# A change to a kernel

A Trainium2 kernel in Tile. Each change is traced through the code before it is run; then its result is given, and at the end why.

## The inputs

The reference program's inputs, by name, type and shape:

~~~text
x: float32 [625, 1024]
src: int32 [20000]
dst: int32 [20000]
edge_type_2: int32 [20000]
L0_gnn_ln_weight: float32 [1024]
L0_gnn_W_rel: float32 [2, 1024, 286]
L0_gnn_W_root: float32 [1024, 286]
L0_gnn_conv_bias: float32 [286]
L0_gnn_wo_weight: float32 [286, 1024]
L0_ffn_rW: float32 [1024, 8]
L0_ffn_rb: float32 [8]
L0_ffn_W1: float32 [8, 1024, 256]
L0_ffn_b1: float32 [8, 256]
L0_ffn_W2: float32 [8, 256, 1024]
L0_ffn_b2: float32 [8, 1024]
L0_ffn_sW1: float32 [2, 1024, 256]
L0_ffn_sb1: float32 [2, 256]
L0_ffn_sW2: float32 [2, 256, 1024]
L0_ffn_sb2: float32 [2, 1024]
~~~

## The kernel

This version passes the check below. Parts that the changes do not touch are left out, as marked.

~~~python
from contextlib import ExitStack
import concourse.bass as bass
import concourse.tile as tile
from concourse import mybir
from concourse._compat import with_exitstack
from concourse.masks import make_identity
F32 = mybir.dt.float32
F16 = mybir.dt.float16
BF16 = mybir.dt.bfloat16
I32 = mybir.dt.int32
I16 = mybir.dt.int16
AF = mybir.ActivationFunctionType
ALU = mybir.AluOpType
AX = mybir.AxisListType
N = 625
D = 1024
E = 20000
R = 2
F = 286
H = 256
NE = 8
NS = 2
TP = 125
NT = N // TP
KD = D // 128
EP = 125
EC = E // EP
WD = 64
NW = 10
ND = NW * WD
SH = 313
PACK = 4096
ROUND = 1.5 * 2.0**23
SLACK = 384
BAND = [
# ... lines 36 to 38 left out
QC = 32
NJ = 14
NM = 5
FK = 96
NFK = 3
HK = H // 128
LN_EPS = 1e-5
T5_EPS = 1e-6
# ... lines 47 to 70 left out
):
    nc = tc.nc
    const = ctx.enter_context(tc.tile_pool(name="const", bufs=1))
    big = ctx.enter_context(tc.tile_pool(name="big", bufs=1))
    small = ctx.enter_context(tc.tile_pool(name="small", bufs=3))
    rows = ctx.enter_context(tc.tile_pool(name="rows", bufs=3))
    wts = ctx.enter_context(tc.tile_pool(name="wts", bufs=2))
    psum = ctx.enter_context(tc.tile_pool(name="psum", bufs=1, space=bass.MemoryType.PSUM))
    def ps_acc(name):
        return psum.tile([128, 512], F32, tag="acc", name=name, bufs=5)
    def ps_mm(name):
        return psum.tile([128, 512], F32, tag="mm", name=name, bufs=3)
    def bcast_rows(v, parts):
        return bass.AP(tensor=v.tensor, offset=v.offset, ap=[[0, parts], [1, v.shape[0]]])
    src_i = const.tile([EP, EC], I32, name="src_i")
    dst_i = const.tile([EP, EC], I32, name="dst_i")
    ety_i = const.tile([EP, EC], I32, name="ety_i")
# ... lines 88 to 90 left out
    xh = big.tile([TP, NT, D], F32, name="xh")
    for t in range(NT):
        nc.sync.dma_start(xh[:, t, :], x[t * TP : (t + 1) * TP, :])
    NV = KD + (NS + NE) * HK
    vec = const.tile([NV, 128], F32, name="vec")
# ... lines 96 to 98 left out
    cb = const.tile([TP, F], F32, name="cb")
    nc.scalar.dma_start(cb, bcast_rows(conv_bias, TP))
    rb_t = const.tile([TP, NE], F32, name="rb_t")
    nc.scalar.dma_start(rb_t, bcast_rows(rb, TP))
    b2x = const.tile([NS + NE, D], F32, name="b2x")
    nc.scalar.dma_start(b2x[:NS], sb2)
    nc.scalar.dma_start(b2x[NS:], b2)
    rw_t = const.tile([128, KD, NE], F32, name="rw_t")
    nc.scalar.dma_start(rw_t, rW.rearrange("(k p) e -> p k e", p=128))
    gnn = ExitStack()
    gbig = gnn.enter_context(tc.tile_pool(name="gbig", bufs=1))
    oneh = gnn.enter_context(tc.tile_pool(name="oneh", bufs=5))
    grow = gnn.enter_context(tc.tile_pool(name="grow", bufs=2))
    wg = gbig.tile([128, KD, R + 1, F], F32, name="wg")
# ... lines 113 to 115 left out
    wo_t = gbig.tile([FK, NFK, D], F32, name="wo_t")
    FL = F - 2 * FK
# ... lines 118 to 121 left out
    def load_expert(i):
        w1 = wts.tile([128, KD, H], F32, tag="w1", name=f"w1_{i}")
        w2 = wts.tile([128, HK, D], F32, tag="w2", name=f"w2_{i}")
        nc.sync.dma_start(w1, experts[i][0].rearrange("(k p) h -> p k h", p=128))
        nc.sync.dma_start(w2, experts[i][1].rearrange("(k p) d -> p k d", p=128))
        loaded[i] = (w1, w2)
    KEYS = R * N
    iota = const.tile([128, KEYS], F16, name="iota")
    nc.gpsimd.iota(iota, pattern=[[1, KEYS]], base=0, channel_multiplier=0,
                   allow_small_or_imprecise_dtypes=True)
    ident = const.tile([128, 128], F32, name="ident")
    make_identity(nc, ident)
    lower = const.tile([TP, NE, NE], F32, name="lower")
# ... lines 135 to 137 left out
    srcf = const.tile([EP, EC], F32, name="srcf")
    nc.vector.tensor_copy(srcf, src_i)
    key = const.tile([EP, EC], F32, name="key")
    nc.vector.scalar_tensor_tensor(key, ety_i, float(N), dst_i, op0=ALU.mult, op1=ALU.add)
    def rsqrt(v, scale, eps, name):
        c = small.tile([TP, 4], F32, tag="rsq", name=name)
        nc.vector.tensor_scalar(c[:, 0:1], v, scale, eps, op0=ALU.mult, op1=ALU.add)
        nc.scalar.activation(c[:, 1:2], c[:, 0:1], AF.Sqrt)
        nc.vector.reciprocal(c[:, 2:3], c[:, 1:2])
        nc.vector.scalar_tensor_tensor(c[:, 3:4], c[:, 2:3], c[:, 0:1], c[:, 2:3],
                                       op0=ALU.mult, op1=ALU.mult)
        nc.vector.tensor_scalar(c[:, 3:4], c[:, 3:4], -0.5, 1.5, op0=ALU.mult, op1=ALU.add)
        r = small.tile([TP, 1], F32, tag="rsqo", name=name + "o")
        nc.vector.tensor_mul(r, c[:, 2:3], c[:, 3:4])
        return r
    def layernorm(row, h, name):
        st = small.tile([TP, 2, 6], F32, tag="st", name=name + "s")
        for s in range(2):
            nc.vector.bn_stats(st[:, s, :], row[:, s * 512 : (s + 1) * 512])
        mv = small.tile([TP, 2], F32, tag="mv", name=name + "m")
        nc.vector.bn_aggr(mv, st.rearrange("p a b -> p (a b)"))
        rstd = rsqrt(mv[:, 1:2], 1.0, LN_EPS, name + "r")
        nc.vector.tensor_scalar(h, row, mv[:, 0:1], rstd, op0=ALU.subtract, op1=ALU.mult)
    vT = const.tile([128, NV], F32, name="vT")
    def transpose_vec():
        p = ps_mm("p_vec")
        nc.tensor.transpose(p[:, :NV], vec, ident[:NV, :NV])
        nc.vector.tensor_copy(vT, p[:, :NV])
    hns = {}
    def norms(t):
        h = rows.tile([TP, D], F32, tag="h", name=f"h_{t}")
        layernorm(xh[:, t, :], h, f"ln1_{t}")
        hn = grow.tile([TP, D], F32, tag="hn", name=f"hn_{t}", bufs=1)
        ss = small.tile([TP, 1], F32, tag="ss", name=f"ss_{t}")
        nc.scalar.activation(hn, h, AF.Square, accum_out=ss)
        r2 = rsqrt(ss, 1.0 / D, T5_EPS, f"t5_{t}")
        nc.scalar.activation(hn, h, AF.Copy, scale=r2)
        nc.vector.tensor_add(xh[:, t, :], xh[:, t, :], h)
        hns[t] = hn
    nT = big.tile([128, KD, N], F32, tag="actT", name="nT")
    def to_columns(t, row, colT, scaled):
        for g in range(2):
            p = ps_mm(f"p_t{g}_{t}")
            pv = p[:, : 4 * TP].rearrange("p (k n) -> p k n", k=4)
            for k in range(4):
                at = (4 * g + k) * 128
                nc.tensor.transpose(pv[:, k, :], row[:, at : at + 128], ident[:TP, :TP])
            o = colT[:, 4 * g : 4 * g + 4, t * TP : (t + 1) * TP]
            if scaled:
                w = vT[:, 4 * g : 4 * g + 4][:, :, None].to_broadcast([128, 4, TP])
                nc.vector.tensor_mul(o, pv, w)
            else:
                nc.scalar.copy(o, pv)
    CT = gbig.tile([128, NM, KEYS], F32, name="CT")
    PASSES = [(0, 418), (418, 418), (836, KEYS - 836)]
    def count_pass(i, between):
        c0, cn = PASSES[i]
        accs = [ps_acc(f"cnt_{i}_{m}") for m in range(NM)]
        for c in range(EC):
            oh_s = oneh.tile([EP, NM * 128], F16, tag="oh_s", name=f"ohs_{i}_{c}")
            nc.vector.tensor_scalar(oh_s, iota[:EP, : NM * 128], srcf[:, c : c + 1], None,
                                    op0=ALU.is_equal)
            oh_k = oneh.tile([EP, 418], F16, tag="oh_k", name=f"ohk_{i}_{c}")
# ... lines 201 to 211 left out
    P = gbig.tile([128, NM, R, F + 1], F32, name="P")
    nc.gpsimd.memset(P[:, :, :, F : F + 1], 1.0)
    agg = gbig.tile([TP, NT, F], F32, name="agg")
    rows_of = [min(128, N - 128 * m) for m in range(NM)]
    def project():
        for m in range(NM):
            n = rows_of[m]
            for r in range(R):
                p = ps_mm(f"p_rel_{m}_{r}")
                for k in range(KD):
                    nc.tensor.matmul(p[:n, :F], nT[:, k, m * 128 : m * 128 + n], wg[:, k, r, :],
                                     start=(k == 0), stop=(k == KD - 1))
                nc.scalar.copy(P[:n, m, r, :F], p[:n, :F])
        for d in range(NT):
            p = ps_mm(f"p_root_{d}")
            for k in range(KD):
                nc.tensor.matmul(p[:TP, :F], nT[:, k, d * TP : (d + 1) * TP], wg[:, k, R, :],
                                 start=(k == 0), stop=(k == KD - 1))
            nc.vector.tensor_add(agg[:, d, :], p[:TP, :F], cb)
    def aggregate(d, r):
        p = ps_mm(f"p_agg_{d}_{r}")
        at = r * N + d * TP
        for m in range(NM):
            n = rows_of[m]
            nc.tensor.matmul(p[:TP, : F + 1], CT[:n, m, at : at + TP], P[:n, m, r, :],
                             start=(m == 0), stop=(m == NM - 1))
        inv = small.tile([TP, 2], F32, tag="inv", name=f"inv_{d}_{r}")
        nc.vector.tensor_scalar(inv[:, 0:1], p[:TP, F : F + 1], 1.0, None, op0=ALU.max)
        nc.vector.reciprocal(inv[:, 1:2], inv[:, 0:1])
        nc.vector.scalar_tensor_tensor(agg[:, d, :], p[:TP, :F], inv[:, 1:2], agg[:, d, :],
                                       op0=ALU.mult, op1=ALU.add)
    els = {}
    def elu(d):
        z = agg[:, d, :]
        lo = grow.tile([TP, F], F32, tag="lo", name=f"lo_{d}")
        nc.vector.tensor_scalar(lo, z, 0.0, None, op0=ALU.min)
        nc.scalar.activation(lo, lo, AF.Exp)
        el = grow.tile([TP, NFK * FK], F32, tag="el", name=f"el_{d}", bufs=3)
        nc.vector.memset(el[:, F:], 0.0)
        nc.vector.tensor_scalar(el[:, :F], z, 0.0, None, op0=ALU.max)
        nc.vector.scalar_tensor_tensor(el[:, :F], lo, -1.0, el[:, :F], op0=ALU.add, op1=ALU.add)
        els[d] = el
    h2s = {}
    def output_proj(d):
        p = ps_mm(f"p_elT_{d}")
        pv = p[:FK, : NFK * TP].rearrange("p (k n) -> p k n", k=NFK)
        for k in range(NFK):
            nc.tensor.transpose(pv[:, k, :], els[d][:, k * FK : (k + 1) * FK], ident[:TP, :TP])
        eT = grow.tile([FK, NFK, TP], F32, tag="eT", name=f"eT_{d}")
# ... lines 261 to 269 left out
        h2 = rows.tile([TP, D], F32, tag="h", name=f"h2_{d}")
        layernorm(xh[:, d, :], h2, f"ln2_{d}")
        h2s[d] = h2
    def between0(c):
        t, at = divmod(c, EC // NT)
        if at == 8:
            norms(t)
        if at == 24:
            if t == 0:
                transpose_vec()
            to_columns(t, hns[t], nT, True)
# ... lines 281 to 286 left out
    h2T = big.tile([128, KD, N], F32, tag="actT", name="h2T")
    gates = const.tile([TP, NT, NE], F32, name="gates")
    def gate(d):
        p = ps_mm(f"p_gate_{d}")
        for k in range(KD):
            nc.tensor.matmul(p[:TP, :NE], h2T[:, k, d * TP : (d + 1) * TP], rw_t[:, k, :],
                             start=(k == 0), stop=(k == KD - 1))
        nc.vector.tensor_add(gates[:, d, :], p[:TP, :NE], rb_t)
# ... lines 295 to 303 left out
    hid = ctx.enter_context(tc.tile_pool(name="hid", bufs=2))
    for d in range(NT):
        gate(d)
    w = const.tile([TP, NT, NS + NE], F32, name="w")
    wT = const.tile([NS + NE, N], F32, name="wT")
    def route():
# ... lines 310 to 312 left out
        above = const.tile(full, F32, name="above")
        equal = const.tile(full, F32, name="equal")
# ... lines 315 to 318 left out
        sel = const.tile([TP, NT, NE], F32, name="sel")
        nc.vector.tensor_reduce(sel, above, axis=AX.X, op=ALU.add)
        nc.vector.tensor_scalar(sel, sel, 1.5, None, op0=ALU.is_lt)
        top = const.tile([TP, NT], F32, name="top")
        nc.vector.tensor_reduce(top, gates, axis=AX.X, op=ALU.max)
        ex = const.tile([TP, NT, NE], F32, name="ex")
# ... lines 325 to 328 left out
        tot = const.tile([TP, NT], F32, name="tot")
        nc.vector.tensor_reduce(tot, ex, axis=AX.X, op=ALU.add)
        inv = const.tile([TP, NT], F32, name="tot_inv")
# ... lines 332 to 349 left out
    CUTS = ((0, 313), (313, N))
    def expert_in(i):
        w1, _ = loaded[i]
        hT = hid.tile([128, HK, N], F32, tag="hT", name=f"hT_{i}")
        for t in range(HK):
            b = KD + i * HK + t
            for a, z in CUTS:
                p = ps_mm(f"p_h_{i}_{t}_{a}")
                for k in range(KD):
                    nc.tensor.matmul(p[:, : z - a], w1[:, k, t * 128 : (t + 1) * 128],
                                     h2T[:, k, a:z], start=(k == 0), stop=(k == KD - 1))
                nc.scalar.activation(hT[:, t, a:z], p[:, : z - a], AF.Gelu, bias=vT[:, b : b + 1])
        hTs[i] = hT
# ... lines 363 to 410 left out
):
    nc = tc.nc
    def pool(stack, name, bufs=1, side="left", **kw):
        return stack.enter_context(tc.tile_pool(name=name, bufs=bufs, side=side,
                                                reuse_waits="tile", **kw))
    const = pool(ctx, "const")
    small = pool(ctx, "small", 3)
    psum = ctx.enter_context(tc.tile_pool(name="psum", bufs=1, space=bass.MemoryType.PSUM))
    dram = ctx.enter_context(tc.tile_pool(name="dram", bufs=1, space=bass.MemoryType.DRAM))
    h2d = dram.tile([N, D], F32, name="h2d")
    x1d = dram.tile([N, D], F32, name="x1d")
    ysd = dram.tile([NJ * 128, D], F32, name="ysd")
    def ps_acc(name):
        return psum.tile([128, 512], F32, tag="acc", name=name, bufs=5)
    def ps_mm(name):
        return psum.tile([128, 512], F32, tag="mm", name=name, bufs=3)
    def bcast_rows(v, parts):
        return bass.AP(tensor=v.tensor, offset=v.offset, ap=[[0, parts], [1, v.shape[0]]])
    gnn = ExitStack()
    gbig = pool(gnn, "gbig")
    gsum = pool(gnn, "gsum")
    rows = pool(gnn, "rows", NT)
    grow = pool(gnn, "grow", 2)
# ... lines 434 to 439 left out
    PARTS = (slice(0, 112), slice(112, TP))
    EH = EC // 2
    rows_i = {}
    for name, v, eng in (("dst", dst, nc.sync), ("ety", edge_type, nc.scalar), ("src", src, nc.scalar)):
        ti = fbig.tile([EH, 2 * EP], I32, name=f"{name}_i")
        eng.dma_start(ti, v.rearrange("(c p) -> c p", p=2 * EP))
        rows_i[name] = ti
    xh = gsum.tile([TP, NT, D], F32, name="xh")
    xr = x.rearrange("(t p) d -> p t d", p=TP)
    for ts in (slice(0, 2), slice(2, NT)):
        for r in PARTS:
            nc.sync.dma_start(xh[r, ts, :], xr[r, ts, :])
    wg = fbig.tile([128, KD, R + 1, F], F32, name="wg")
    for r in range(R):
        nc.sync.dma_start(wg[:, :, r, :], W_rel[r].rearrange("(k p) f -> p k f", p=128))
    nc.sync.dma_start(wg[:, :, R, :], W_root.rearrange("(k p) f -> p k f", p=128))
    ident = const.tile([128, 128], F32, name="ident")
    make_identity(nc, ident)
    KEYS = R * ND
    iota = fbig.tile([128, 128], F16, name="iota")
    nc.gpsimd.iota(iota, pattern=[[1, 128]], base=0, channel_multiplier=0,
                   allow_small_or_imprecise_dtypes=True)
    iotk = fbig.tile([128, KEYS], F16, name="iotk")
    nc.gpsimd.iota(iotk, pattern=[[WD, NW], [ND, R], [1, WD]], base=0, channel_multiplier=0,
                   allow_small_or_imprecise_dtypes=True)
    onec = const.tile([128, 1], F32, name="onec")
    nc.vector.memset(onec, 1.0)
    epsc = {}
    for i, eps in enumerate((LN_EPS, T5_EPS)):
        epsc[eps] = const.tile([TP, 1], F32, name=f"eps_{i}")
        nc.vector.memset(epsc[eps], eps)
    NV = KD + (NS + NE) * HK
    vec = fbig.tile([NV, 128], F32, name="vec")
    nc.gpsimd.dma_start(vec[:KD], ln_w.rearrange("(k p) -> k p", p=128))
    nc.gpsimd.dma_start(vec[KD : KD + NS * HK], sb1.rearrange("e (t p) -> (e t) p", p=128))
    nc.gpsimd.dma_start(vec[KD + NS * HK : NV], b1.rearrange("e (t p) -> (e t) p", p=128))
    cb = gbig.tile([TP, F], F32, name="cb")
    nc.gpsimd.dma_start(cb, bcast_rows(conv_bias, TP))
    rb_t = const.tile([128, 1], F32, name="rb_t")
    nc.vector.memset(rb_t, 0.0)
    for i in range(NT - 1):
        nc.gpsimd.dma_start(rb_t[QC * i : QC * i + NE], rb.rearrange("(e o) -> e o", o=1))
    b2x = gbig.tile([3 * QC, D], F32, name="b2x")
    nc.gpsimd.memset(b2x, 0.0)
    for i in range(9):
        at = i // 3 * QC + i % 3 * (NS + NE)
        nc.gpsimd.dma_start(b2x[at : at + NS], sb2)
        nc.gpsimd.dma_start(b2x[at + NS : at + NS + NE], b2)
    b23 = const.tile([3 * QC, D], BF16, name="b23")
    b2h = gbig.tile([3 * QC, D], BF16, name="b2h")
    def bias_parts():
        for j in range(3):
            nc.gpsimd.tensor_copy(b2h, b2x)
            nc.gpsimd.tensor_copy(b23[j * QC : (j + 1) * QC], b2h[j * QC : (j + 1) * QC])
            if j < 2:
                nc.gpsimd.tensor_sub(b2x, b2x, b2h)
    rw_t = const.tile([128, KD, QC], F32, name="rw_t")
    nc.vector.memset(rw_t[:, :, NE:], 0.0)
    nc.gpsimd.dma_start(rw_t[:, :, :NE], rW.rearrange("(k p) e -> p k e", p=128))
    wo_t = gbig.tile([FK, NFK, D], F32, name="wo_t")
    FL = F - 2 * FK
    nc.sync.dma_start(wo_t[:, :2, :], wo[: 2 * FK].rearrange("(t p) m -> p t m", p=FK))
    nc.sync.dma_start(wo_t[:FL, 2, :], wo[2 * FK :])
    SP_, KW_, VV_ = range(3)
    cols = fbig.tile([EP, 3, EC, 2], F16, name="cols")
    def edge_columns():
        rowf = fbig.tile([EH, 2, 2 * EP], F32, name="rowf")
        nc.vector.tensor_copy(rowf[:, 0], rows_i["src"])
        nc.vector.scalar_tensor_tensor(rowf[:, 1], rows_i["ety"], float(ND), rows_i["dst"],
                                       op0=ALU.mult, op1=ALU.add)
        p = ps_mm("p_edge")
        pv = p[:EP, : 2 * EC].rearrange("p (a j c) -> p a j c", a=2, j=2)
        for a in (0, 1):
            for j in range(2):
                nc.tensor.transpose(pv[:, a, j, :], rowf[:, a, j * EP : (j + 1) * EP], ident[:EH, :EH])
        wide = [EP, EH, 2, 2]
        def column(v):
            return v.rearrange("p (c j) b -> p c j b", j=2)
        def pairs(v):
            return v.rearrange("p j c -> p c j")[:, :, :, None].to_broadcast(wide)
        q = fbig.tile([EP, 3, 2, EH], F32, name="q")
        nc.vector.tensor_scalar(q[:, 0], pv[:, 0], -float(TP // 2), 1.0 / TP, op0=ALU.add, op1=ALU.mult)
        nc.vector.tensor_scalar(q[:, 1], q[:, 0], ROUND, -ROUND, op0=ALU.add, op1=ALU.add)
        nc.vector.scalar_tensor_tensor(q[:, 2], q[:, 1], -float(TP), pv[:, 0], op0=ALU.mult, op1=ALU.add)
        nc.vector.tensor_copy(column(cols[:, SP_]), pairs(q[:, 2]))
        nc.vector.tensor_scalar(column(cols[:, VV_].bitcast(I16)), pairs(q[:, 1]), 4096.0, 7168.0,
                                op0=ALU.mult, op1=ALU.add)
        nc.vector.tensor_copy(column(cols[:, KW_]), pairs(pv[:, 1]))
    flagf = const.tile([1, 2], F32, name="flagf")
    deg = const.tile([TP, R * NT], F32, name="deg")
    def check():
        p = ps_mm("p_deg")
        nc.tensor.matmul(p[:1, : R * NT], onec[:TP], deg, start=True, stop=True)
        nc.vector.tensor_reduce(flagf[:, 0:1], p[:1, : R * NT], axis=AX.X, op=ALU.add)
        nc.vector.tensor_scalar(flagf[:, 0:1], flagf[:, 0:1], float(E), None, op0=ALU.not_equal)
    def rsqrt(v, eps, name):
        c = small.tile([TP, 4], F32, tag="rsq", name=name)
        nc.scalar.activation(c[:, 3:4], v, AF.Sqrt, bias=epsc[eps])
        nc.vector.reciprocal(c[:, 0:1], c[:, 3:4])
        nc.vector.scalar_tensor_tensor(c[:, 1:2], v, eps, c[:, 0:1], op0=ALU.add, op1=ALU.mult)
        nc.vector.scalar_tensor_tensor(c[:, 2:3], c[:, 1:2], -0.5, c[:, 0:1],
                                       op0=ALU.mult, op1=ALU.mult)
        r = small.tile([TP, 1], F32, tag="rsqo", name=name + "o")
        nc.vector.scalar_tensor_tensor(r, c[:, 2:3], 1.5, c[:, 0:1], op0=ALU.add, op1=ALU.mult)
        return r
    def layernorm(row, h, name):
        st = small.tile([TP, 2, 6], F32, tag="st", name=name + "s")
        for s in range(2):
            nc.vector.bn_stats(st[:, s, :], row[:, s * 512 : (s + 1) * 512])
        mv = small.tile([TP, 2], F32, tag="mv", name=name + "m")
        nc.vector.bn_aggr(mv, st.rearrange("p a b -> p (a b)"))
        rstd = rsqrt(mv[:, 1:2], LN_EPS, name + "r")
        nc.vector.tensor_scalar(h, row, mv[:, 0:1], rstd, op0=ALU.subtract, op1=ALU.mult)
        return mv[:, 1:2], rstd
    vT = const.tile([128, NV], F32, name="vT")
    def transpose_vec():
        p = ps_mm("p_vec")
        nc.tensor.transpose(p[:, :NV], vec, ident[:NV, :NV])
        nc.vector.tensor_copy(vT, p[:, :NV])
    hs = {}
    r2 = const.tile([TP, 2, NT], F32, name="r2")
    def norms(t):
        h = rows.tile([TP, D], F32, tag="h", name=f"h_{t}")
        var, rstd = layernorm(xh[:, t, :], h, f"ln1_{t}")
        ms = small.tile([TP, 1], F32, tag="ms", name=f"ms_{t}")
        nc.vector.scalar_tensor_tensor(ms, var, rstd, rstd, op0=ALU.mult, op1=ALU.mult)
        r = rsqrt(ms, T5_EPS, f"t5_{t}")
        nc.vector.tensor_copy(r2[:, 0, t : t + 1], r)
        nc.vector.tensor_scalar(r2[:, 1, t : t + 1], r, 16.0 ** -t, None, op0=ALU.mult)
        hs[t] = h
    def add_h(t):
        nc.vector.tensor_add(xh[:, t, :], xh[:, t, :], hs[t])
    nT = fbig.tile([128, KD, N], F32, name="nT")
    def to_columns(t, row, colT, scaled):
        for g in range(2):
            p = ps_mm(f"p_t{g}_{t}")
            pv = p[:, : 4 * TP].rearrange("p (k n) -> p k n", k=4)
            for k in range(4):
                at = (4 * g + k) * 128
                nc.tensor.transpose(pv[:, k, :], row[:, at : at + 128], ident[:TP, :TP])
            o = colT[:, 4 * g : 4 * g + 4, t * TP : (t + 1) * TP]
            if scaled:
                for k in range(4):
                    at = 4 * g + k
                    nc.scalar.activation(o[:, k, :], pv[:, k, :], AF.Copy, scale=vT[:, at : at + 1])
            else:
                nc.scalar.copy(o, pv)
    CT = cbig.tile([TP, NT, KEYS], F32, name="CT")
    mask = const.tile([TP, NT], I32, name="mask")
    for m in range(NT):
        nc.gpsimd.memset(mask[:, m : m + 1], 15 << 4 * m)
    def count_out(w, acc):
        xi = crow.tile([TP, R * WD], I32, tag="xi", name=f"xi_{w}")
        nc.scalar.activation(xi, acc[:TP, : R * WD], AF.Copy, scale=256.0)
        five = [TP, NT, R * WD]
        ct = crow.tile(five, I32, tag="ct", name=f"ct_{w}")
        nc.vector.tensor_tensor(ct, xi[:, None, :].to_broadcast(five),
                                mask[:, :, None].to_broadcast(five), op=ALU.bitwise_and)
        for r in range(R):
            o = CT[:, :, r * ND + w * WD : r * ND + (w + 1) * WD]
            nc.scalar.copy(o, ct[:, :, r * WD : (r + 1) * WD])
    GROUP = 4
    groups = []
    for c in range(EC):
        if groups and len(groups[-1]) < GROUP and BAND[groups[-1][0]] == BAND[c]:
            groups[-1].append(c)
        else:
            groups.append([c])
    def count_windows(between):
        accs = {}
        for cs in groups:
            c0, g = cs[0], len(cs)
            lo, hi = BAND[c0]
            kn = (hi - lo + 1) * 128
            oh_s = oneh.tile([EP, GROUP, 128], F16, tag="oh_s", name=f"ohs_{c0}")
            oh_k = oneh.tile([EP, GROUP, 256], F16, tag="oh_k", name=f"ohk_{c0}")
            def both(what, n):
                return [EP, g, n // 2, 2], cols[:, what, c0 : c0 + g][:, :, None, :].to_broadcast([EP, g, n // 2, 2])
            def halves(v):
                return v.rearrange("p g (a b) -> p g a b", b=2)
            shape, key = both(SP_, 128)
            row = iota[:EP].rearrange("p (a b) -> p a b", b=2)
            os = halves(oh_s[:, :g, :])
            nc.vector.tensor_tensor(os, row[:, None].to_broadcast(shape), key, op=ALU.is_equal)
            nc.vector.tensor_tensor(os, os, both(VV_, 128)[1], op=ALU.mult)
            shape, key = both(KW_, kn)
            row = iotk[:EP, lo * 128 : lo * 128 + kn].rearrange("p (a b) -> p a b", b=2)
            nc.vector.tensor_tensor(halves(oh_k[:, :g, :kn]), row[:, None].to_broadcast(shape), key,
                                    op=ALU.is_equal)
            for i, c in enumerate(cs):
                for w in range(lo, hi + 1):
                    first = c == 0 or BAND[c - 1][1] < w
                    last = c == EC - 1 or BAND[c + 1][0] > w
                    if first:
                        accs[w] = ps_acc(f"cnt_{w}")
                    nc.tensor.matmul(accs[w][:, : R * WD], oh_s[:, i, :],
                                     oh_k[:, i, (w - lo) * 128 : (w - lo + 1) * 128],
                                     start=first, stop=last)
                    if last:
                        count_out(w, accs.pop(w))
                between(c)
    P = cbig.tile([TP, NT, R, F + 1], F32, name="P")
    for m in range(NT):
        nc.gpsimd.memset(P[:, m, :, F : F + 1], 16.0 ** -m)
    agg = gbig.tile([TP, NT, F], F32, name="agg")
    def project(i):
        m, r = divmod(i, R + 1)
        p = ps_acc(f"p_pr_{m}_{r}")
        for k in range(KD):
            nc.tensor.matmul(p[:TP, :F], nT[:, k, m * TP : (m + 1) * TP], wg[:, k, r, :],
                             start=(k == 0), stop=(k == KD - 1))
        if r < R:
            nc.scalar.activation(P[:, m, r, :F], p[:TP, :F], AF.Copy, scale=r2[:, 1, m : m + 1])
        else:
            nc.vector.scalar_tensor_tensor(agg[:, m, :], p[:TP, :F], r2[:, 0, m : m + 1], cb,
                                           op0=ALU.mult, op1=ALU.add)
    def aggregate(d, r):
        p = ps_mm(f"p_agg_{d}_{r}")
        at = r * ND + d * TP
        for m in range(NT):
            nc.tensor.matmul(p[:TP, : F + 1], CT[:, m, at : at + TP], P[:, m, r, :],
                             start=(m == 0), stop=(m == NT - 1))
        nc.scalar.copy(deg[:, R * d + r : R * d + r + 1], p[:TP, F : F + 1])
        inv = small.tile([TP, 2], F32, tag="inv", name=f"inv_{d}_{r}")
        nc.vector.tensor_scalar(inv[:, 0:1], p[:TP, F : F + 1], 1.0, None, op0=ALU.max)
        nc.vector.reciprocal(inv[:, 1:2], inv[:, 0:1])
        nc.vector.scalar_tensor_tensor(agg[:, d, :], p[:TP, :F], inv[:, 1:2], agg[:, d, :],
                                       op0=ALU.mult, op1=ALU.add)
    els = {}
    def elu(d):
        z = agg[:, d, :]
        lo = grow.tile([TP, F], F32, tag="lo", name=f"lo_{d}")
        nc.vector.tensor_scalar(lo, z, 0.0, None, op0=ALU.min)
        nc.scalar.activation(lo, lo, AF.Exp)
        el = grow.tile([TP, NFK * FK], F32, tag="el", name=f"el_{d}", bufs=2)
        nc.vector.memset(el[:, F:], 0.0)
        nc.vector.tensor_scalar(el[:, :F], z, 0.0, None, op0=ALU.max)
        nc.vector.scalar_tensor_tensor(el[:, :F], lo, -1.0, el[:, :F], op0=ALU.add, op1=ALU.add)
        els[d] = el
    eTs = {}
    def elu_columns(d):
        p = ps_mm(f"p_elT_{d}")
        pv = p[:FK, : NFK * TP].rearrange("p (k n) -> p k n", k=NFK)
        for k in range(NFK):
            nc.tensor.transpose(pv[:, k, :], els[d][:, k * FK : (k + 1) * FK], ident[:TP, :TP])
        eT = grow.tile([FK, NFK, TP], F32, tag="eT", name=f"eT_{d}", bufs=NT)
        nc.scalar.copy(eT, pv)
        eTs[d] = eT
    h2s = {}
    def output_proj(d):
        eT = eTs[d]
        for s in range(2):
            at = slice(s * 512, (s + 1) * 512)
            p = ps_acc(f"p_y_{d}_{s}")
            for k in range(NFK):
# ... lines 695 to 697 left out
            nc.vector.tensor_add(xh[:, d, at], xh[:, d, at], p[:TP, :])
        h2 = rows.tile([TP, D], F32, tag="h", name=f"h2_{d}")
        layernorm(xh[:, d, :], h2, f"ln2_{d}")
        h2s[d] = h2
        for g in PARTS:
            at = slice(d * TP + g.start, d * TP + g.stop)
            nc.gpsimd.dma_start(h2d[at, :], h2[g, :])
            nc.gpsimd.dma_start(x1d[at, :], xh[g, d, :])
    edge_columns()
    def between(c):
        t, at = divmod(c, 6)
        if t < NT and at == 0:
            norms(t)
        if t < NT and at == 4:
            if t == 0:
                transpose_vec()
            to_columns(t, hs[t], nT, True)
        t, at = divmod(c - 24, 6)
        if t >= 0 and at == 0 and t < NT * (R + 1):
            project(t)
        t, at = divmod(c - 60, 16)
        if t >= 0 and at == 0 and t < NT:
            add_h(t)
        t, at = divmod(c - 112, 12)
        if t >= 0 and at == 0 and t < NT - 1:
            for r in range(R):
                aggregate(t, r)
            elu(t)
        if t >= 1 and at == 0 and t - 1 < NT - 1:
            elu_columns(t - 1)
# ... lines 728 to 731 left out
    w1a = pool(in_w, "w1a", side="right").tile([128, NE, KD, H], F32, name="w1a")
    def load_w1(es):
        for e in es:
            nc.sync.dma_start(w1a[:, e], W1[e].rearrange("(k p) h -> p k h", p=128))
    load_w1(range(2))
    sh_in = ExitStack()
    for s in range(NT + 2):
        if s == 0:
            for r in range(R):
                aggregate(NT - 1, r)
            elu_columns(NT - 2)
            elu(NT - 1)
            check()
            cnts.close()
            shi = pool(sh_in, "shi", side="right")
            sw1 = shi.tile([128, NS, KD, H], F32, name="sw1")
            for i in range(NS):
                nc.sync.dma_start(sw1[:, i], sW1[i].rearrange("(k p) h -> p k h", p=128))
            load_w1(range(2, NE))
            h2T = shi.tile([128, KD, N], F32, name="h2T")
        if s < NT:
            output_proj(s)
        if s == 0:
            elu_columns(NT - 1)
        if 0 <= s - 2 < NT:
            to_columns(s - 2, h2s[s - 2], h2T, False)
    gnn.close()
    hid = pool(ctx, "hid")
    io = pool(ctx, "io", 3)
    w2a = pool(ctx, "w2a").tile([128, NE, HK, D], F32, name="w2a")
    for e in range(NE):
        nc.sync.dma_start(w2a[:, e], W2[e].rearrange("(k p) d -> p k d", p=128))
    CUTS = ((0, 313), (313, N))
    gT = hid.tile([128, 2, TP], F32, name="gT")
    gates = const.tile([TP, NT, NE], F32, name="gates")
    def gate():
        p = ps_mm("p_gate")
        for ts in (range(NT - 1), range(NT - 1, NT)):
            at = ts[0] // (NT - 1)
            for k in range(KD):
# ... lines 772 to 779 left out
        pv = p[:TP, : NT * QC].rearrange("p (t e) -> p t e", t=NT)
        nc.vector.tensor_copy(gates, pv[:, :, :NE])
    w = const.tile([TP, NT, NS + NE], F32, name="w")
    wT = hid.tile([3 * QC, N], BF16, name="wT")
    sel = const.tile([TP, NT, NE], F16, name="sel")
    wide = [TP, NT, NE]
    def route():
# ... lines 787 to 789 left out
        lower = const.tile([TP, NE, NE], F32, name="lower")
# ... lines 791 to 793 left out
        above = hid.tile(full, F32, name="above")
        equal = hid.tile(full, F32, name="equal")
# ... lines 796 to 799 left out
        cnt = const.tile(wide, F32, name="cnt")
        nc.vector.tensor_reduce(cnt, above, axis=AX.X, op=ALU.add)
        nc.vector.tensor_scalar(sel, cnt, 1.5, None, op0=ALU.is_lt)
        top = const.tile([TP, NT], F32, name="top")
        nc.vector.tensor_reduce(top, gates, axis=AX.X, op=ALU.max)
        ex = const.tile(wide, F32, name="ex")
# ... lines 806 to 808 left out
        tot = const.tile([TP, NT], F32, name="tot")
        nc.vector.tensor_reduce(tot, ex, axis=AX.X, op=ALU.add)
        inv = const.tile([TP, NT], F32, name="tot_inv")
# ... lines 812 to 814 left out
    shT = hid.tile([128, NS, HK, N], F32, name="shT")
    def shared_in(i, t):
        b = KD + i * HK + t
        for a, z in CUTS:
            p = ps_acc(f"p_sh_{i}_{t}_{a}")
            for k in range(KD):
                nc.tensor.matmul(p[:, : z - a], sw1[:, i, k, t * 128 : (t + 1) * 128],
                                 h2T[:, k, a:z], start=(k == 0), stop=(k == KD - 1))
            nc.scalar.activation(shT[:, i, t, a:z], p[:, : z - a], AF.Gelu, bias=vT[:, b : b + 1])
    idx = const.tile([TP, 2, NT], I32, name="idx")
    wab = const.tile([TP, 2, NT], F32, name="wab")
    tok = const.tile([128, NJ], I32, name="tok")
    ej = const.tile([1, NJ], I32, name="ej")
    def slots():
        below = const.tile([TP, TP], F16, name="below")
# ... lines 830 to 832 left out
        ones = const.tile([TP, TP], F16, name="ones")
# ... lines 834 to 846 left out
        ti = const.tile([TP, NE], I32, name="ti")
        nc.vector.tensor_scalar(ti, q[:TP, :NE], 127.0, None, op0=ALU.add)
        nc.vector.tensor_scalar(ti, ti, 7, None, op0=ALU.arith_shift_right)
        sc = const.tile([TP, 4, 2 * NE], F32, name="sc")
# ... lines 851 to 856 left out
        pos = const.tile(wide, F32, name="pos")
        nc.vector.scalar_tensor_tensor(pos, base[:, None, :].to_broadcast(wide), 128.0, rank,
                                       op0=ALU.mult, op1=ALU.add)
        m = const.tile([TP, 2, NT, NE], F32, name="m")
        nc.vector.scalar_tensor_tensor(m[:, 0], pos, -4096.0, sel, op0=ALU.add, op1=ALU.mult)
        nc.vector.tensor_mul(m[:, 1], pos, sel)
        ab = const.tile([TP, 2, NT], F32, name="ab")
# ... lines 864 to 870 left out
        full = const.tile([TP, 2, NT], I32, name="full")
        nc.vector.tensor_copy(full, ab)
        nc.vector.tensor_scalar(idx, ab, float(NJ * 128 - 1), None, op0=ALU.min)
        col = const.tile([TP, 2, NT], I32, name="col")
        nc.vector.tensor_scalar(col, full, 7, None, op0=ALU.arith_shift_right)
        nc.vector.tensor_scalar(full, full, 127, None, op0=ALU.bitwise_and)
        pc = const.tile([TP, 2, 2, NT], F16, name="pc")
        nc.vector.tensor_copy(pc[:, 0], full)
        nc.vector.tensor_copy(pc[:, 1], col)
        it = const.tile([TP, 128], F16, name="it")
        nc.gpsimd.iota(it, pattern=[[1, 128]], base=0, channel_multiplier=0,
                       allow_small_or_imprecise_dtypes=True)
        tid = const.tile([TP, NT], F16, name="tid")
        nc.gpsimd.iota(tid, pattern=[[TP, NT]], base=0, channel_multiplier=1,
                       allow_small_or_imprecise_dtypes=True)
        oh = hid.tile([TP, 2, NT, 128], F16, name="oh")
        oj = const.tile([TP, 2, NT, NJ], F16, name="oj")
# ... lines 888 to 900 left out
        ge = const.tile([1, NJ, NE], F32, name="ge")
        nc.vector.tensor_tensor(ge, end[:1, None, :].to_broadcast([1, NJ, NE]),
                                it[:1, :NJ][:, :, None].to_broadcast([1, NJ, NE]), op=ALU.is_le)
        gs = const.tile([1, NJ], F32, name="gs")
# ... lines 905 to 908 left out
    def weights_T():
        nc.vector.tensor_scalar(w[:, :, NS:], w[:, :, NS:], float(NS), None, op0=ALU.mult)
        NW_ = NS + NE
        part = hid.tile([TP, NT, 3 * QC], F32, name="part")
        nc.vector.memset(part, 0.0)
        near = const.tile([TP, NT, NW_], BF16, name="near")
# ... lines 915 to 935 left out
    hjT = mid.tile([128, NJ, HK, 128], F32, name="hjT")
# ... lines 937 to 942 left out
    def fetch(j):
        xs = io.tile([128, D], F32, tag="io", name=f"xs_{j}")
# ... lines 945 to 947 left out
        t_ = xt.tile([128, KD, 128], F32, tag="xsT", name=f"xsT_{j}")
# ... lines 949 to 960 left out
    def expert_in(j):
        p = ps_mm(f"p_h_{j}")
        for k in range(KD):
            nc.tensor.matmul(p[:, :H], xsT[j][:, k, :], w1a[:, bass.ds(e_of[j], 1), k, :],
                             start=(k == 0), stop=(k == KD - 1))
        h = xt.tile([128, H], F32, tag="hj", name=f"hj_{j}")
        nc.vector.tensor_copy(h, p[:, :H])
        p_hs[j] = h
    bT = vT[:, KD + NS * HK :].rearrange("p (e t) -> p e t", t=HK)
    def expert_mid(j):
        p = ps_mm(f"p_hT_{j}")
        for t in range(HK):
            nc.tensor.transpose(p[:, t * 128 : (t + 1) * 128], p_hs[j][:, t * 128 : (t + 1) * 128], ident)
        for t in range(HK):
            nc.scalar.activation(hjT[:, j, t, :], p[:, t * 128 : (t + 1) * 128], AF.Gelu,
                                 bias=bT[:, bass.ds(e_of[j], 1), t])
# ... lines 977 to 986 left out
    sw2 = late.tile([128, NS, HK, D], F32, name="sw2")
    for i in range(NS):
        nc.gpsimd.dma_start(sw2[:, i], sW2[i].rearrange("(k p) d -> p k d", p=128))
    x1 = late.tile([TP, NT, D], F32, name="x1")
# ... lines 991 to 993 left out
    for j in range(NJ):
        y = gat.tile([128, D], F32, tag="y", name=f"ys_{j}")
# ... lines 996 to 1006 left out
    for d in range(NT):
        for a in range(2):
            g = gat.tile([TP, D], F32, tag="g", bufs=6, name=f"g_{d}_{a}")
# ... lines 1010 to 1027 left out
def gnn_ffn_kernel(tc, *args):
    nc = tc.nc
    with tc.tile_pool(name="flags", bufs=1) as flags:
        flag = flags.tile([1, 1], I32, name="flag")
        sparse_kernel(tc, flag, *args)
        off = nc.values_load(flag, min_val=0, max_val=EC * 4 + 1)
        with tc.If(off > 0):
            dense_kernel(tc, *args)
_INS = [
# ... lines 1037 to 1040 left out
_OUTS = [((N, D), "float32")]
def kernel(**inputs):
# ... lines 1043 to 1048 left out
    arrays, args = {}, []
    for name in _INS:
        a = _np.ascontiguousarray(inputs[name])
        arrays[f"in_{name}_dram"] = a
        args.append(nc.dram_tensor(f"in_{name}_dram", a.shape, _mybir.dt.from_np(a.dtype), kind="ExternalInput").ap())
    for i, (shape, dtype) in enumerate(_OUTS):
        dt = _mybir.dt.from_np(_np.dtype(dtype))
        args.append(nc.dram_tensor(f"out_{i}_dram", shape, dt, kind="ExternalOutput").ap())
# ... lines 1057 to 1061 left out
~~~

## The check

Each version is built for the chip and then run in the instruction-level simulator with its race detector on. The run must end, and the outputs must be finite and agree with the reference within bounds. A version can fail by a data race, a semaphore race, a deadlock, NaN or inf, wrong values, a read of memory that it has not written, or a refusal by the build. The simulator fills memory that was never written with NaN and refuses most reads of bytes that still belong to an earlier tile. Tile gives a tile its slot at its first write; tiles of one tag take their slots in the order in which the code first writes them, while other ready work may be reordered; a deadlock over slots is found when the kernel is built.

## Change 1, to the kernel above

~~~diff
--- before.py
+++ after.py
@@ -440,19 +440,24 @@
     PARTS = (slice(0, 112), slice(112, TP))
     EH = EC // 2
     rows_i = {}
-    for name, v, eng in (("dst", dst, nc.sync), ("ety", edge_type, nc.scalar), ("src", src, nc.scalar)):
+    for name, v, eng in (("src", src, nc.sync), ("dst", dst, nc.scalar), ("ety", edge_type, nc.gpsimd)):
         ti = fbig.tile([EH, 2 * EP], I32, name=f"{name}_i")
         eng.dma_start(ti, v.rearrange("(c p) -> c p", p=2 * EP))
         rows_i[name] = ti
-    xh = gsum.tile([TP, NT, D], F32, name="xh")
-    xr = x.rearrange("(t p) d -> p t d", p=TP)
-    for ts in (slice(0, 2), slice(2, NT)):
-        for r in PARTS:
-            nc.sync.dma_start(xh[r, ts, :], xr[r, ts, :])
+    xh = gsum.tile([128, NT, D], F32, name="xh")
     wg = fbig.tile([128, KD, R + 1, F], F32, name="wg")
+    def load_x(t, n):
+        nc.sync.dma_start(xh[:, t : t + n, :], bass.AP(tensor=x.tensor, offset=x.offset + t * TP * D,
+                                                       ap=[[D, 128], [TP * D, n], [1, D]]))
+    def load_w(r, w):
+        nc.sync.dma_start(wg[:, :, r, :], w.rearrange("(k p) f -> p k f", p=128))
+    load_x(0, 2)
+    load_w(R, W_root)
+    load_x(2, 2)
+    for r in PARTS:
+        nc.sync.dma_start(xh[r, NT - 1, :], x[(NT - 1) * TP + r.start : (NT - 1) * TP + r.stop, :])
     for r in range(R):
-        nc.sync.dma_start(wg[:, :, r, :], W_rel[r].rearrange("(k p) f -> p k f", p=128))
-    nc.sync.dma_start(wg[:, :, R, :], W_root.rearrange("(k p) f -> p k f", p=128))
+        load_w(r, W_rel[r])
     ident = const.tile([128, 128], F32, name="ident")
     make_identity(nc, ident)
     KEYS = R * ND
@@ -532,15 +537,15 @@
         nc.tensor.matmul(p[:1, : R * NT], onec[:TP], deg, start=True, stop=True)
         nc.vector.tensor_reduce(flagf[:, 0:1], p[:1, : R * NT], axis=AX.X, op=ALU.add)
         nc.vector.tensor_scalar(flagf[:, 0:1], flagf[:, 0:1], float(E), None, op0=ALU.not_equal)
-    def rsqrt(v, eps, name):
-        c = small.tile([TP, 4], F32, tag="rsq", name=name)
-        nc.scalar.activation(c[:, 3:4], v, AF.Sqrt, bias=epsc[eps])
-        nc.vector.reciprocal(c[:, 0:1], c[:, 3:4])
-        nc.vector.scalar_tensor_tensor(c[:, 1:2], v, eps, c[:, 0:1], op0=ALU.add, op1=ALU.mult)
-        nc.vector.scalar_tensor_tensor(c[:, 2:3], c[:, 1:2], -0.5, c[:, 0:1],
-                                       op0=ALU.mult, op1=ALU.mult)
-        r = small.tile([TP, 1], F32, tag="rsqo", name=name + "o")
-        nc.vector.scalar_tensor_tensor(r, c[:, 2:3], 1.5, c[:, 0:1], op0=ALU.add, op1=ALU.mult)
+    def rsqrt(v, eps, name, n=1):
+        c = small.tile([TP, 4, NT], F32, tag="rsq", name=name)
+        c = [c[:, i, :n] for i in range(4)]
+        nc.scalar.activation(c[3], v, AF.Sqrt, bias=epsc[eps])
+        nc.vector.reciprocal(c[0], c[3])
+        nc.vector.scalar_tensor_tensor(c[1], v, eps, c[0], op0=ALU.add, op1=ALU.mult)
+        nc.vector.scalar_tensor_tensor(c[2], c[1], -0.5, c[0], op0=ALU.mult, op1=ALU.mult)
+        r = small.tile([TP, NT], F32, tag="rsqo", name=name + "o")[:, :n]
+        nc.vector.scalar_tensor_tensor(r, c[2], 1.5, c[0], op0=ALU.add, op1=ALU.mult)
         return r
     def layernorm(row, h, name):
         st = small.tile([TP, 2, 6], F32, tag="st", name=name + "s")
@@ -550,25 +555,41 @@
         nc.vector.bn_aggr(mv, st.rearrange("p a b -> p (a b)"))
         rstd = rsqrt(mv[:, 1:2], LN_EPS, name + "r")
         nc.vector.tensor_scalar(h, row, mv[:, 0:1], rstd, op0=ALU.subtract, op1=ALU.mult)
-        return mv[:, 1:2], rstd
     vT = const.tile([128, NV], F32, name="vT")
     def transpose_vec():
         p = ps_mm("p_vec")
         nc.tensor.transpose(p[:, :NV], vec, ident[:NV, :NV])
         nc.vector.tensor_copy(vT, p[:, :NV])
     hs = {}
-    r2 = const.tile([TP, 2, NT], F32, name="r2")
-    def norms(t):
+    mv = const.tile([TP, NT, 2], F32, name="mv1")
+    rstd = const.tile([TP, NT], F32, name="rstd")
+    sc2 = const.tile([TP, 2, NT], F32, name="sc2")
+    sixteenth = const.tile([TP, NT], F32, name="sixteenth")
+    for t in range(NT):
+        nc.gpsimd.memset(sixteenth[:, t : t + 1], 16.0 ** -t)
+    def stats(t):
+        st = small.tile([TP, 2, 6], F32, tag="st", name=f"st_{t}")
+        for s in range(2):
+            nc.vector.bn_stats(st[:, s, :], xh[:TP, t, s * 512 : (s + 1) * 512])
+        nc.vector.bn_aggr(mv[:, t, :], st.rearrange("p a b -> p (a b)"))
+        neg = small.tile([TP, 1], F32, tag="neg", name=f"neg_{t}")
+        nc.vector.tensor_scalar(neg, mv[:, t, 0:1], -1.0, None, op0=ALU.mult)
         h = rows.tile([TP, D], F32, tag="h", name=f"h_{t}")
-        var, rstd = layernorm(xh[:, t, :], h, f"ln1_{t}")
-        ms = small.tile([TP, 1], F32, tag="ms", name=f"ms_{t}")
-        nc.vector.scalar_tensor_tensor(ms, var, rstd, rstd, op0=ALU.mult, op1=ALU.mult)
-        r = rsqrt(ms, T5_EPS, f"t5_{t}")
-        nc.vector.tensor_copy(r2[:, 0, t : t + 1], r)
-        nc.vector.tensor_scalar(r2[:, 1, t : t + 1], r, 16.0 ** -t, None, op0=ALU.mult)
+        nc.scalar.activation(h, xh[:TP, t, :], AF.Identity, bias=neg)
         hs[t] = h
+    def scales(a, b):
+        n = b - a
+        var = mv[:, a:b, 1]
+        nc.vector.tensor_copy(rstd[:, a:b], rsqrt(var, LN_EPS, f"ln1_{a}", n))
+        ms = small.tile([TP, NT], F32, tag="ms", name=f"ms_{a}")
+        nc.vector.tensor_mul(ms[:, :n], var, rstd[:, a:b])
+        nc.vector.tensor_mul(ms[:, :n], ms[:, :n], rstd[:, a:b])
+        r = rsqrt(ms[:, :n], T5_EPS, f"t5_{a}", n)
+        nc.vector.tensor_mul(sc2[:, 0, a:b], r, rstd[:, a:b])
+        nc.vector.tensor_mul(sc2[:, 1, a:b], sc2[:, 0, a:b], sixteenth[:, a:b])
     def add_h(t):
-        nc.vector.tensor_add(xh[:, t, :], xh[:, t, :], hs[t])
+        nc.vector.scalar_tensor_tensor(xh[:TP, t, :], hs[t], rstd[:, t : t + 1], xh[:TP, t, :],
+                                       op0=ALU.mult, op1=ALU.add)
     nT = fbig.tile([128, KD, N], F32, name="nT")
     def to_columns(t, row, colT, scaled):
         for g in range(2):
@@ -578,10 +599,11 @@
                 at = (4 * g + k) * 128
                 nc.tensor.transpose(pv[:, k, :], row[:, at : at + 128], ident[:TP, :TP])
             o = colT[:, 4 * g : 4 * g + 4, t * TP : (t + 1) * TP]
-            if scaled:
+            if scaled and g:
+                nc.vector.tensor_mul(o, pv, vT[:, 4 : 8][:, :, None].to_broadcast([128, 4, TP]))
+            elif scaled:
                 for k in range(4):
-                    at = 4 * g + k
-                    nc.scalar.activation(o[:, k, :], pv[:, k, :], AF.Copy, scale=vT[:, at : at + 1])
+                    nc.scalar.activation(o[:, k, :], pv[:, k, :], AF.Copy, scale=vT[:, k : k + 1])
             else:
                 nc.scalar.copy(o, pv)
     CT = cbig.tile([TP, NT, KEYS], F32, name="CT")
@@ -643,15 +665,16 @@
         nc.gpsimd.memset(P[:, m, :, F : F + 1], 16.0 ** -m)
     agg = gbig.tile([TP, NT, F], F32, name="agg")
     def project(i):
-        m, r = divmod(i, R + 1)
+        r, m = divmod(i, NT)
+        r = (r - 1) % (R + 1)
         p = ps_acc(f"p_pr_{m}_{r}")
         for k in range(KD):
             nc.tensor.matmul(p[:TP, :F], nT[:, k, m * TP : (m + 1) * TP], wg[:, k, r, :],
                              start=(k == 0), stop=(k == KD - 1))
         if r < R:
-            nc.scalar.activation(P[:, m, r, :F], p[:TP, :F], AF.Copy, scale=r2[:, 1, m : m + 1])
+            nc.scalar.activation(P[:, m, r, :F], p[:TP, :F], AF.Copy, scale=sc2[:, 1, m : m + 1])
         else:
-            nc.vector.scalar_tensor_tensor(agg[:, m, :], p[:TP, :F], r2[:, 0, m : m + 1], cb,
+            nc.vector.scalar_tensor_tensor(agg[:, m, :], p[:TP, :F], sc2[:, 0, m : m + 1], cb,
                                            op0=ALU.mult, op1=ALU.add)
     def aggregate(d, r):
         p = ps_mm(f"p_agg_{d}_{r}")
@@ -695,36 +718,39 @@
                 n = FK if k < NFK - 1 else FL
                 nc.tensor.matmul(p[:TP, :], eT[:n, k, :], wo_t[:n, k, at],
                                  start=(k == 0), stop=(k == NFK - 1))
-            nc.vector.tensor_add(xh[:, d, at], xh[:, d, at], p[:TP, :])
+            nc.vector.tensor_add(xh[:TP, d, at], xh[:TP, d, at], p[:TP, :])
         h2 = rows.tile([TP, D], F32, tag="h", name=f"h2_{d}")
-        layernorm(xh[:, d, :], h2, f"ln2_{d}")
+        layernorm(xh[:TP, d, :], h2, f"ln2_{d}")
         h2s[d] = h2
         for g in PARTS:
             at = slice(d * TP + g.start, d * TP + g.stop)
             nc.gpsimd.dma_start(h2d[at, :], h2[g, :])
             nc.gpsimd.dma_start(x1d[at, :], xh[g, d, :])
     edge_columns()
+    after = {c: [] for c in range(EC)}
+    def at(c, f, *args):
+        after[c].append((f, args))
+    for t, (c0, c1) in enumerate(((0, 5), (1, 9), (10, 17), (14, 21), (18, 25))):
+        at(c0, stats, t)
+        at(c1, to_columns, t, None, nT, True)
+    at(4, transpose_vec)
+    at(6, scales, 0, 2)
+    at(15, scales, 2, 4)
+    at(19, scales, 4, NT)
+    for i, c in enumerate((10, 15, 18, 22, 26, *range(34, 114, 8))):
+        at(c, project, i)
+    for t in range(NT):
+        at(40 + 16 * t, add_h, t)
+    for d, cs in enumerate(((70, 110), (78, 114), (118, 126), (138, 144))):
+        for r in range(R):
+            at(cs[r], aggregate, d, r)
+        at(cs[1], elu, d)
+        at(cs[1] + 8, elu_columns, d)
     def between(c):
-        t, at = divmod(c, 6)
-        if t < NT and at == 0:
-            norms(t)
-        if t < NT and at == 4:
-            if t == 0:
-                transpose_vec()
-            to_columns(t, hs[t], nT, True)
-        t, at = divmod(c - 24, 6)
-        if t >= 0 and at == 0 and t < NT * (R + 1):
-            project(t)
-        t, at = divmod(c - 60, 16)
-        if t >= 0 and at == 0 and t < NT:
-            add_h(t)
-        t, at = divmod(c - 112, 12)
-        if t >= 0 and at == 0 and t < NT - 1:
-            for r in range(R):
-                aggregate(t, r)
-            elu(t)
-        if t >= 1 and at == 0 and t - 1 < NT - 1:
-            elu_columns(t - 1)
+        for f, args in after[c]:
+            if f is to_columns:
+                args = (args[0], hs[args[0]], *args[2:])
+            f(*args)
     bias_parts()
     count_windows(between)
     front.close()
@@ -739,7 +765,6 @@
         if s == 0:
             for r in range(R):
                 aggregate(NT - 1, r)
-            elu_columns(NT - 2)
             elu(NT - 1)
             check()
             cnts.close()
~~~

### Trace

**Step 1. Hunks in order.**
- Loads: `src` goes on sync, `dst` on scalar, `ety` on gpsimd. `xh` becomes `[128, NT, D]`. `load_x` uses a hand-built DRAM pattern of 128 rows. `wg` slice R is loaded first.
- `rsqrt`: takes width `n`, with tag `rsq` `[TP, 4, NT]` and tag `rsqo` `[TP, NT]`.
- `norms` is replaced by `stats` and `scales`. New const tiles are `mv1`, `rstd`, `sc2` and `sixteenth`, and there is a new tag `neg`. `add_h` applies `rstd`.
- `to_columns`: group 1 moves to VectorE.
- `project`: new order (root, relation 0, relation 1), scaled by `sc2`.
- `output_proj`: reads `xh[:TP]`.
- `between`: becomes a table `after`. `elu_columns(NT - 2)` leaves the tail.

**Step 2. Input loads.** `load_x(0, 2)` reads rows t*125 + p with p = 0..127. For t = 1 the last row is 252. `load_x(2, 2)` ends at 375 + 127 = 502, below 625. The last tile uses `PARTS`: rows 500..611 and 612..624, so partitions 0..124. Both sides of the patterned DMA have shape [128, 2, 1024]. The partition dimension is dim 0 on the SBUF side, and only the source repeats rows, which the Trainium skill's DMA page permits. Partitions 125..127 of `xh[:, 4]` are never written. Does anything read them? The readers are `xh[:TP, t, ...]` in `stats`, both `xh` operands of `add_h`, `xh[:TP, d, at]`, `layernorm(xh[:TP, d, :]...)` and `xh[g, d, :]` with g ending at 125. None reaches partition 125.

**Step 3. Edge loads.** The dtypes are equal on both sides (I32 tiles, no cast), so any of the three queues is legal. The names `src`, `dst` and `ety` still fill `rows_i` before `edge_columns()` reads them.

**Step 4. Widened `rsqrt`.** `c = [c[:, i, :n] ...]` gives four [TP, n] views. In `scales(0, 2)`, `var = mv[:, 0:2, 1]` is [TP, 2] with step 2, and all operands are two wide. The bias `epsc[eps]` is [TP, 1]. In `layernorm`, n is 1, so `rstd` is [TP, 1] and legal as a pointer scalar. `layernorm` has its own local `mv` and `rstd`, so the outer tiles are not touched. Is a `small` slot held too long? The first result is copied into `rstd[:, a:b]` at once and the second is consumed by the next multiply. At most two are alive out of three.

**Step 5. Algebra.** `h` is x - mean, from `AF.Identity` with bias `neg` = -mean. `ms` = var*rstd², and `sc2[0]` = r*rstd. Projection is linear in rows, so scaling (x - mean)*w@W by r*rstd equals the former result. `sc2[1]` adds 16^-m, matching the `P[..., F]` memset of 16^-m and the `mask` nibbles. `add_h` gives h*rstd + x, as before. `sixteenth` is filled for all five columns by the memsets before `scales`.

**Step 6. `to_columns`.** Group 1 multiplies `pv` [128, 4, 125] (PSUM) by `vT[:, 4:8]` broadcast (SBUF). That is one PSUM input for VectorE, which is legal, and it writes F32 to SBUF. Group 0 uses `vT[:, k]` for k = 0..3. `vT` is written by `transpose_vec` at c = 4, and the first use is at c = 5.

**Step 7. Early schedule.** `stats` runs at 0, 1, 10, 14, 18; `to_columns` at 5, 9, 17, 21, 25; `scales` at 6 (tiles 0, 1), 15 (2, 3) and 19 (4). `scales(0, 2)` follows stats 0 and 1. `scales(2, 4)` at 15 follows stats 3 at 14. `scales(4, 5)` at 19 follows 18. `hs[args[0]]` is looked up when called, after its `stats`. Root projections run at 10, 15, 18, 22, 26, each after its column step. At c = 15 `scales` was registered before `project`, and project(1) needs only tile 1 anyway.

**Step 8. Projections.** The list has 5 + len(range(34, 114, 8)) = 5 + 10 = 15 entries, equal to NT*(R+1). i = 0..4 gives r = (0-1)%3 = 2; i = 5..9 gives r = 0 at 34..66; i = 10..14 gives r = 1 at 74..106. Aggregates with r = 0 begin at 70, and those with r = 1 at 110. All of `P[:, m, r, :]` is written before each. `agg[:, d]` gets its root part by 26.

**Step 9. Are the `CT` windows ready?** d = 0 needs columns 0..124, windows 0 and 1; d = 1 windows 1..3; d = 2 windows 3..5; d = 3 (375..499) windows 5..7. The values of `BAND` are in left-out lines. If bands follow a destination order with `SLACK` = 384 edges, window w ends near (64(w+1)*32 + 384)/125: 35.8 for w = 1, 68.6 for w = 3, 101.4 for w = 5, 134.1 for w = 7. The first aggregates are at 70, 78, 118 and 138. The narrowest margin is about four chunks. `count_out` is called before `between(c)` for the same chunk. This closes on the estimate, with residual doubt from the unseen table.

**Step 10. Tail and slots.** `elu` runs at 110, 114, 126, 144 and `elu_columns` at 118, 122, 134, 152, all below 160. With two `el` slots, el_2 at 126 follows the release of el_0 at 118, and el_3 at 144 follows el_1 at 122. el_4 comes in the tail after el_3 was read at 152, so the removed `elu_columns(NT - 2)` is accounted for. `h` has five slots. The `add_h` calls run at 40..104 and release `h_0`..`h_4` before `h2_*`. `deg` columns 0..7 are written here and 8, 9 in the tail before `check()`.

**Step 11. PSUM.** `acc` has 5 banks, with at most two windows per chunk (`oh_k` is 256 wide) and one-shot projections. A projection's evacuation needs only `sc2`, `cb`, `P` or `agg`, none of which waits on a later accumulator. Every `mm` tile is evacuated inside its own function. No cycle appears.

**Step 12. Names and space.** `def at` follows the top-level assignment `at = i // 3 * QC ...`; the other `at` names are function locals or are assigned after the last `at(c, ...)` call. With 32-byte padding, `const` grows by 64 + 32 + 32 = 128 bytes, `rsq` by 3*(96-32) = 192 and `neg` by 96, so 416 bytes per partition. Around `route` the visible large tiles are w1a 65536, w2a 65536, sw1 16384, h2T 20000, shT 10000 and io 12288, together 189744. Hid and const tiles bring roughly 18 KB more, against about 212,800. Hidden tiles keep the total from being formed, but a few KB seem to remain.

**Step 13. Weighing.** No certain fault was found. The riskiest new access is `aggregate(3, 0)` at 138, reading window 7 of `CT`; it is covered by `if last: count_out(w, accs.pop(w))` near chunk 134. Next comes the 128-row load, closed by the `[:TP]` reads. The forecast is a pass, with small doubts over `BAND` and the space total.

Verdict before the run: it passes the check (chance of passing: 87 in 100).

### Result

The version passed the check.

## Why change 1 passed

A near version read memory that it had not written, or went out of bounds:

~~~text
RuntimeError: Attempt to read data for sbuf tensor sc2_173 (id: 32) accessed memory that's uninitialized
~~~

From that version to this one:

~~~diff
--- before.py
+++ after.py
@@ -735,6 +735,7 @@
         at(c1, to_columns, t, None, nT, True)
     at(4, transpose_vec)
-    at(11, scales, 0, 2)
-    at(23, scales, 2, NT)
+    at(6, scales, 0, 2)
+    at(15, scales, 2, 4)
+    at(19, scales, 4, NT)
     for i, c in enumerate((10, 15, 18, 22, 26, *range(34, 114, 8))):
         at(c, project, i)
~~~

The change splits what `norms(t)` did per tile into `stats` and a later batched `scales`, so the new risk is a projection placed in the table before its scale exists. The rule comes from the code and the message: in straight Tile code, outside run-time loops and critical sections, a read of a tile only sees bytes that an instruction written earlier in program order has filled, and `at(c, ...)` fixes that order here. `project(i)` for i = 0..4 reads `sc2[:, 0, m : m + 1]` at chunks 10, 15, 18, 22, 26. Here `at(6, scales, 0, 2)` precedes 10 and 15. `at(15, scales, 2, 4)` precedes 18 and 22, and `at(19, scales, 4, NT)` precedes 26. Each batch also follows its last `stats` (chunks 1, 14, 18).

The near version had `at(11, scales, 0, 2)` and `at(23, scales, 2, NT)`. Its `project(0)` at 10 came one chunk before columns 0 and 1 were filled. Its `project(2)` at 18 and `project(3)` at 22 came before 23. The message names `sc2_173` as uninitialized; the pair is likely `project(0)` against `scales(0, 2)`, the first such read in program order. The other two early reads were not reported separately. Relation projections start at 34, after every `scales`, in both versions.

On a chip. No chip run of this version is shown, and a pass in the simulator leaves that open.

The trace in hindsight. Step 7 decided the case by listing `scales` at 6, 15 and 19 beside the root projections at 10, 15, 18, 22, 26. It compared the two lists outright only at chunk 15, and did not set `project(0)` at 10, `project(2)` at 18 and `project(3)` at 22 against the `scales` call that fills their columns of `sc2`, the places where the near version was exposed; step 11 names `sc2` only as something that every projection's evacuation needs. The final step named `aggregate(3, 0)` as riskiest instead. Step 9 rested on an estimate, because the values of `BAND` are left out; step 12 on a guess of the remaining space. The pass settles both doubts for the build and the simulator on the check's inputs.

To carry over. When a per-tile computation is split into stages and batched in a hand-written schedule, list for every consumer the position of its read beside the position of the batch that writes that tile's column, and check that each write is issued first.
